# Deferred collection of the slot-table PSUM accumulators into the next batch, and reordered first expert weight loads

A Trainium2 kernel in raw Bass, reviewed for correctness before it was run.

## The reference

~~~python
import numpy as np
import jax
import jax.numpy as jnp
def _softmax(x, axis=-1):
    return jax.nn.softmax(x, axis=axis)
def _gelu(x):
    return jax.nn.gelu(x, approximate=True)
def _silu(x):
    return jax.nn.silu(x)
def _sigmoid(x):
    return jax.nn.sigmoid(x)
def _layernorm(x, axis=-1, eps=1e-05):
    m = jnp.mean(x, axis=axis, keepdims=True)
    v = jnp.var(x, axis=axis, keepdims=True)
    return (x - m) / jnp.sqrt(v + eps)
def _scatter_add(tgt, idx, src, axis=0):
    return tgt.at[idx].add(src)
def _segment_sum(src, seg, n):
    return jax.ops.segment_sum(src, seg, n)
kernel_name = 'mk_adaln_d1_jaxref_r4_df1b01'
def setup_inputs(seed: int=0):
    np.random.seed(seed)
    _w = jnp.asarray
    def _L0_attn_setup():
        import jax, jax.numpy as jnp
        import numpy as np
        B, T, C, H = (2, 512, 512, 16)
        HD = C // H
        BASE = 10000.0
        def _rope_tables(seq_len, d):
            p = jnp.arange(d // 2, dtype=jnp.float32)
            theta = jnp.power(BASE, -2.0 ** p / d)
            pos = jnp.arange(1, seq_len + 1, dtype=jnp.float32)[:, None]
            c = pos * theta
            ang = jnp.concatenate([c, c], axis=-1)
            return (jnp.cos(ang), jnp.sin(ang))
        def _rope(x):
            d = x.shape[-1]
            cos, sin = _rope_tables(x.shape[-2], d)
            half = d // 2
            x_rot = jnp.concatenate([-x[..., half:], x[..., :half]], axis=-1)
            return x * cos + x_rot * sin
        key = jax.random.key(seed)
        k1, k2, k3 = jax.random.split(key, 3)
        x = jax.random.normal(k1, (B, T, C), dtype=jnp.float32)
        Wqkv = jax.random.normal(k2, (3 * C, C), dtype=jnp.float32) * 0.02
        bqkv = jnp.zeros((3 * C,), dtype=jnp.float32)
        Wo = jax.random.normal(k3, (C, C), dtype=jnp.float32) * 0.02
        bo = jnp.zeros((C,), dtype=jnp.float32)
        return {'x': x, 'Wqkv': Wqkv, 'bqkv': bqkv, 'Wo': Wo, 'bo': bo}
    _L0_attn_in = _L0_attn_setup()
    def _L0_ffn_setup():
        import jax, jax.numpy as jnp
        import numpy as np
        NUM_EXPERTS = 128
        NUM_KEPT = 48
        TOP_K = 8
        HIDDEN = 512
        INTER = 192
        CAP = 192
        BATCH, SEQ = (2, 256)
        key = jax.random.key(seed)
        k1, k2, k3, k4 = jax.random.split(key, 4)
        hidden_states = jax.random.normal(k1, (BATCH, SEQ, HIDDEN), jnp.float32)
        gate_weight = jax.random.normal(k2, (NUM_EXPERTS, HIDDEN), jnp.float32) * 0.02
        gate_up_proj = jax.random.normal(k3, (NUM_KEPT, 2 * INTER, HIDDEN), jnp.float32) * 0.02
        down_proj = jax.random.normal(k4, (NUM_KEPT, HIDDEN, INTER), jnp.float32) * 0.02
        o2n = -np.ones(NUM_EXPERTS, np.int32)
        o2n[np.arange(NUM_KEPT) * 2] = np.arange(NUM_KEPT, dtype=np.int32)
        old_to_new = jnp.asarray(o2n)
        return {'hidden_states': hidden_states, 'gate_weight': gate_weight, 'gate_up_proj': gate_up_proj, 'down_proj': down_proj, 'old_to_new': old_to_new}
    _L0_ffn_in = _L0_ffn_setup()
    _L0_c = _w((lambda *s: np.random.randn(*s).astype(np.float32) * 0.05)(4, 512))
    _L0_wmod = _w((lambda *s: np.random.randn(*s).astype(np.float32) * 0.05)(512, 6 * 512) * 512 ** (-0.5))
    _d = {'L0_attn_x': _L0_attn_in['x'], 'L0_attn_Wqkv': _L0_attn_in['Wqkv'], 'L0_attn_bqkv': _L0_attn_in['bqkv'], 'L0_attn_Wo': _L0_attn_in['Wo'], 'L0_attn_bo': _L0_attn_in['bo'], 'L0_ffn_gate_weight': _L0_ffn_in['gate_weight'], 'L0_ffn_gate_up_proj': _L0_ffn_in['gate_up_proj'], 'L0_ffn_down_proj': _L0_ffn_in['down_proj'], 'L0_ffn_old_to_new': _L0_ffn_in['old_to_new'], 'L0_c': _L0_c, 'L0_wmod': _L0_wmod}
    _x0 = _d['L0_attn_x']
    _d['L0_attn_x'] = jax.random.normal(jax.random.fold_in(jax.random.key(seed), 1), (4, 2048, 512), dtype=_x0.dtype)
    del _x0
    return _d
def reference(L0_attn_x, L0_attn_Wqkv, L0_attn_bqkv, L0_attn_Wo, L0_attn_bo, L0_ffn_gate_weight, L0_ffn_gate_up_proj, L0_ffn_down_proj, L0_ffn_old_to_new, L0_c, L0_wmod):
    def _L0_attn_ref(x, Wqkv, bqkv, Wo, bo):
        import jax, jax.numpy as jnp
        import numpy as np
        B, T, C, H = (2, 512, 512, 16)
        HD = C // H
        BASE = 10000.0
        def _rope_tables(seq_len, d):
            p = jnp.arange(d // 2, dtype=jnp.float32)
            theta = jnp.power(BASE, -2.0 ** p / d)
            pos = jnp.arange(1, seq_len + 1, dtype=jnp.float32)[:, None]
            c = pos * theta
            ang = jnp.concatenate([c, c], axis=-1)
            return (jnp.cos(ang), jnp.sin(ang))
        def _rope(x):
            d = x.shape[-1]
            cos, sin = _rope_tables(x.shape[-2], d)
            half = d // 2
            x_rot = jnp.concatenate([-x[..., half:], x[..., :half]], axis=-1)
            return x * cos + x_rot * sin
        b, t, c = x.shape
        qkv = x @ Wqkv.T + bqkv
        q, k, v = jnp.split(qkv, 3, axis=-1)
        def to_heads(z):
            return z.reshape(b, t, H, HD).transpose(0, 2, 1, 3)
        q, k, v = (to_heads(q), to_heads(k), to_heads(v))
        q = _rope(q)
        k = _rope(k)
        scale = 1.0 / jnp.sqrt(jnp.float32(HD))
        att = jnp.einsum('bhqd,bhkd->bhqk', q, k) * scale
        causal = jnp.tril(jnp.ones((t, t), dtype=bool))
        att = jnp.where(causal, att, -jnp.inf)
        att = jax.nn.softmax(att, axis=-1)
        y = jnp.einsum('bhqk,bhkd->bhqd', att, v)
        y = y.transpose(0, 2, 1, 3).reshape(b, t, c)
        y = y @ Wo.T + bo
        return y
    def _L0_ffn_ref(hidden_states, gate_weight, gate_up_proj, down_proj, old_to_new):
        import jax, jax.numpy as jnp
        import numpy as np
        NUM_EXPERTS = 128
        NUM_KEPT = 48
        TOP_K = 8
        HIDDEN = 512
        INTER = 192
        CAP = 192
        BATCH, SEQ = (2, 256)
        B, S, H = hidden_states.shape
        x = hidden_states.reshape(-1, H)
        T = x.shape[0]
        logits = x @ gate_weight.T
        logits = jnp.where(old_to_new[None, :] == -1, -jnp.inf, logits)
        probs = jax.nn.softmax(logits.astype(jnp.float32), axis=-1).astype(logits.dtype)
        top_v, top_i = jax.lax.top_k(probs, TOP_K)
        top_v = top_v / jnp.sum(top_v, axis=-1, keepdims=True)
        sel_new = old_to_new[top_i]
        E = gate_up_proj.shape[0]
        flat_e = sel_new.reshape(-1)
        flat_w = top_v.reshape(-1)
        tok = jnp.repeat(jnp.arange(T), TOP_K)
        oh = (flat_e[:, None] == jnp.arange(E)[None, :]).astype(jnp.int32)
        pos = jnp.sum(jnp.cumsum(oh, axis=0) * oh, axis=-1) - 1
        valid = pos < CAP
        pos_c = jnp.where(valid, pos, CAP)
        xb = jnp.zeros((E, CAP + 1, H), x.dtype).at[flat_e, pos_c].set(x[tok])
        xb = xb[:, :CAP]
        gu = jnp.einsum('ech,eoh->eco', xb, gate_up_proj)
        g, u = jnp.split(gu, 2, axis=-1)
        h = jax.nn.silu(g) * u
        out = jnp.einsum('eci,ehi->ech', h, down_proj)
        y = out[flat_e, jnp.minimum(pos_c, CAP - 1)]
        w = flat_w * valid.astype(flat_w.dtype)
        final = jnp.zeros_like(x).at[tok].add(y * w[:, None])
        return final.reshape(B, S, H)
    x = L0_attn_x
    mod = (_silu(L0_c) @ L0_wmod).reshape(L0_c.shape[0], 6, 1, -1)
    sa, ca, ga, sb, cb, gb = (mod[:, 0], mod[:, 1], mod[:, 2], mod[:, 3], mod[:, 4], mod[:, 5])
    ga = (2 * (ga >= 0) - 1) * jnp.maximum(jnp.abs(ga), 0.25)
    gb = (2 * (gb >= 0) - 1) * jnp.maximum(jnp.abs(gb), 0.25)
    h = _layernorm(x, axis=-1) * (1 + ca) + sa
    x = x + ga * _L0_attn_ref(h, L0_attn_Wqkv, L0_attn_bqkv, L0_attn_Wo, L0_attn_bo)
    h = _layernorm(x, axis=-1) * (1 + cb) + sb
    x = x + gb * _L0_ffn_ref(h, L0_ffn_gate_weight, L0_ffn_gate_up_proj, L0_ffn_down_proj, L0_ffn_old_to_new)
    return x
_drawn_inputs = setup_inputs
def setup_inputs(seed=0):
    import zlib
    import numpy as np
    out = dict(_drawn_inputs(seed))
    spreads = {'L0_attn_bqkv': (0.0, 0.669), 'L0_attn_bo': (0.0, 0.331)}
    factors = {'L0_attn_Wqkv': 8.0,
     'L0_attn_Wo': 4.521,
     'L0_ffn_gate_weight': 8.0,
     'L0_ffn_gate_up_proj': 8.0,
     'L0_ffn_down_proj': 8.0}
    for name, (base, spread) in spreads.items():
        noise = np.random.default_rng([zlib.crc32(name.encode()), seed]).standard_normal(out[name].shape)
        drawn = base * np.exp(spread * noise) if base else spread * noise
        out[name] = jnp.asarray(drawn.astype(out[name].dtype))
    for name, factor in factors.items():
        out[name] = (out[name] * factor).astype(out[name].dtype)
    return out
~~~

## The kernel before

This version passed the check below.

Parts that the change does not touch are left out, as marked.

~~~python
from contextlib import ExitStack
import numpy as np
import concourse.bass as bass
from concourse import mybir
F32 = mybir.dt.float32
F32R = mybir.dt.float32r
BF16 = mybir.dt.bfloat16
I32 = mybir.dt.int32
ALU = mybir.AluOpType
ACT = mybir.ActivationFunctionType
AX = mybir.AxisListType
P = 128
NB, T, C, H, HD = 4, 2048, 512, 16, 32
KT = C // P
CH = 512
NCH = T // CH
TPC = CH // P
NT = T // P
GH = P // HD
NG = H // GH
NTOK = NB * T
NOLD, NEW, TOPK = 128, 48, 8
CAP, INTER = 192, 192
HALF = CAP // 2
GATE = C + NEW
ROW = GATE + C
NROW = NTOK + CAP
EPS = 1e-5
SCALE = float(HD) ** -0.5
NEG = -1e30
FLOOR = -104.0
TURN, HELD = 8, 4
BIG = 16384.0
SA, CA1, GA, SB, CB1, GB = range(6)
K_ID, K_NEG = 0, 128
K_I48, K_B16, K_P1, K_BD, K_DUM, K_T4, K_MH = 640, 704, 720, 721, 729, 745, 749
KEPT = 753
K_U, K_ONE, K_MT = KEPT, KEPT + 128, KEPT + 256
NK = 1265
ONE = 1
# ... lines 41 to 57 left out
def rope_tables():
# ... lines 59 to 64 left out
    return (np.tile(np.concatenate([cos, cos]), (GH, 1)),
            np.tile(np.concatenate([-sin, sin]), (GH, 1)))
def plan():
    return [(qb, c, min(CH, (qb + 1) * P - c * CH)) for qb in range(NT) for c in range(qb // TPC + 1)]
TILES = plan()
NTILE = len(TILES)
SHAPES = ((2, 2), (3, 2, 3), (3, 3, 3, 3), (3, 3, 3, 3, 2, 2))
ROUNDS = [(j, tuple(range(sum(shape[:r]), sum(shape[:r + 1])))) for j, shape in enumerate(SHAPES) for r in range(len(shape))]
NR = len(ROUNDS)
NPT, NSM, LAG = 12, 4, 3
N_JOIN = 2 * NCH - 1
NS1 = NS2 = 3
NCK = NCH * NG
# ... lines 78 to 83 left out
FIRST_ROUND = [min(r for r in range(NR) if ROUNDS[r][0] == j) for j in range(NCH)]
LAST_ROUND = [max(r for r in range(NR) if ROUNDS[r][0] == j) for j in range(NCH)]
LAST_USE = {(j, i): r for r, (j, ks) in enumerate(ROUNDS) for i in range(len(ks))}
N_SUM = sum(len(ks) - 1 for _, ks in ROUNDS)
SUMS = [sum(len(ks) - 1 for _, ks in ROUNDS[:r + 1]) for r in range(NR)]
ROUND_OF = {tile_at(j, k): r for r, (j, ks) in enumerate(ROUNDS) for k in ks}
# ... lines 90 to 117 left out
FIRST_HALF = sum(qb < NT // 2 for qb, _, _ in TILES)
LAST_CHUNK = sum(qb < NT - TPC for qb, _, _ in TILES) + 8
TILES_FROM = 2
FIRST_TILES_FROM = 4
OUT_AT = (10, 10, 11, 12, 13, 14, 15, 16)
# ... lines 123 to 176 left out
NV, NPT_B = NR * H, NTILE * H
def moved(nn):
    return 16 * sum(3 if m % NCH == 0 else 4 for m in range(nn % 2, nn + 1, 2))
STEPS = front() + stream()
USES = [step for step in STEPS if step[0] in ("max", "row")]
EMPTIED = {step: n + 1 for n, step in enumerate(step for step in STEPS if step[0] in ("max", "vproj"))}
FIRST = [step for step in STEPS if step[0] in ("turn", "proj", "vproj")]
N_USE, N_ROW, N_DVE, N_FIRST, N_V = len(USES), 2 * H, len(EMPTIED), len(FIRST), NT
N_QT = N_FIRST - N_V
NFB = 5
# ... lines 187 to 216 left out
TERMS = ((0, 0), (1, 0), (0, 1))
ROUTING = routing()
TURNED = [step for step in ROUTING if step[0] in ("turn", "back", "old", "place")]
N_TURNED = len(TURNED)
# ... lines 221 to 235 left out
def adaln_block(nc, x, wqkv, bqk, bv, wo, bo, cT, wmod, gwT, o2n_col, o2n_row, wgu, wdn, cos, sin, kst, out):
    with ExitStack() as ctx:
        sems = []
        def sem(name, bumped=True):
            s = ctx.enter_context(nc.semaphore(name))
# ... lines 241 to 243 left out
        def dram(name, shape, dt=F32):
            return nc.dram_tensor(name, shape, dt, kind="Internal").ap()
# ... lines 246 to 258 left out
        BASE = (nc.sbuf_base + 63) // 64 * 64
        K = place("consts", [P, KEPT], F32)
# ... lines 261 to 274 left out
        PHASE = at[0]
        QK = place("QK", [P, 2, 2, T], F32R)
        QK_END = at[0]
        V = place("V", [P, 2, NT, P], F32)
        V_END = at[0]
# ... lines 280 to 282 left out
        OD_AT = at[0]
        od = place("od", [P, 2, CH], F32)
        den = place("den", [P, T], F32)
        OT_AT = at[0]
        ot = place("ot", [P, T], F32)
        FRONT_AT = at[0]
# ... lines 289 to 293 left out
        C_END = at[0]
        cs = place("cs", [P, 2, 2, CH], F32)
        W_AT = at[0]
        W = place("W", [P, 2, KT, 3, NG * P], F32R)
# ... lines 298 to 305 left out
        SPARE_AT = at[0]
# ... lines 307 to 362 left out
        POS_AT = at[0]
# ... lines 364 to 385 left out
        X = place("X", [HALF, HELD, 2, ROW], F32)
        Wg = place("Wg", [P, HELD, KT, 2 * INTER], F32)
        Wd = place("Wd", [HALF, HELD, 2, C], F32)
        XT = place("XT", [P, 2, 2, 2, CAP], F32)
# ... lines 390 to 393 left out
        PS = ctx.enter_context(nc.psum_tensor("PS", [P, 8, 512], F32))
        S1 = [PS[:, 0], PS[:, 1], PS[:, 2]]
        S2 = [PS[:, 3], PS[:, 4], PS[:, 5]]
        O = [PS[:, 6], PS[:, 7]]
        FB = [PS[:, 3 + i] for i in range(NFB)]
# ... lines 399 to 506 left out
        ENGINES = 5
        LOADED = 6 * 16
# ... lines 509 to 534 left out
        def _(sp):
            for s in sems:
                sp.sem_inc(s, HELD if s is landed else ONE)
            for dst, src in ((K[:, :], kst[:, 0:KEPT]), (kset[:, :], kst[:, KEPT:NK]), (csT[:, :, :], cT), (wm[:, :, :], wmod),
                             (oc[:, :], o2n_col), (orow[:, :], o2n_row.partition_broadcast(P))):
# ... lines 540 to 561 left out
            for b in batches(sp):
# ... lines 563 to 687 left out
                        store_tokens(j + 1)
                    store_rows(j)
                if not last_batch(b):
                    wait_apart(sp, w_in, 16 * (b + 1) + 128)
                for i in range(2):
                    wait_apart(sp, x1_out[i], 32 * (b + 1))
                wait_apart(sp, h2_out, 64 * (b + 1))
                wait_apart(sp, g_out, 64 * (b + 1))
            meet(sp, 2 * NB + 1)
            def weights_of(ee, u):
                sp.dma_start(Wg[:, u % HELD], wgu[TURN * ee + u]).then_inc(we_in[u % HELD], 16)
                sp.dma_start(Wd[:, u % HELD], wdn[TURN * ee + u]).then_inc(we_in[u % HELD], 16)
            def list_of(ee, u):
                here = idxd[bass.ds(ee * (256 * TURN), 256 * TURN)].rearrange("(a e b) -> e a b", e=8, b=16)[u, 0:CAP // 16]
                for f in range(2):
                    own = slice(f * HALF // 16, (f + 1) * HALF // 16)
                    sp.dma_start(it[:, u, f:f + 1], here[own].rearrange("a (b o) -> a b o", o=1),
                                 allow_slow_non_contiguous=True).then_inc(it_in[u], 16)
            for u in range(HELD - 1):
                weights_of(0, u)
            wait_apart(sp, slots_sb, 1)
            sp.dma_start(idxd.rearrange("(g p b) -> p g b", g=6, p=P), sidx[:, :, :]).then_inc(slots_out, 16)
            wait_apart(sp, slots_out, 16)
            wait_apart(sp, gb_out, 16 * NB * H)
            for u in range(HELD):
                list_of(0, u)
            def ahead_of(ee, u, follow):
                if follow >= HELD - 1:
                    wait_apart(sp, d_ps, 2 * (TURN * ee + u))
                    weights_of(*later(ee, u, HELD - 1))
                if follow >= HELD:
                    wait_apart(sp, landed, TURN * ee + u)
                    ee, u = later(ee, u, HELD)
                    list_of(ee, u)
            per_expert(sp, ahead_of)
        @block.gpsimd
        def _(pool):
            nc.gpsimd.memset(zrow[:, :], 0.0).then_inc(zero_ready, 1)
            nc.gpsimd.memset(tot[:, :], 0.0)
            nc.gpsimd.memset(Racc[:, :, :], 0.0)
            pool.wait_ge(w_upper, ONE + 1)
            for k in range(KT):
                last = nc.gpsimd.tensor_tensor(W[:, 1, k], Wraw[:, k], W[:, 0, k], ALU.subtract)
            last.then_inc(w_lower, 1)
            def power(b, j):
# ... lines 733 to 740 left out
            for b in batches(pool):
# ... lines 742 to 745 left out
                def widen(j):
# ... lines 747 to 749 left out
                    else:
                        pool.wait_ge(c_in[j % 2], ONE + 32 * (b + 1))
                    nc.gpsimd.tensor_tensor(xc[:, j % 2], xc[:, j % 2], rows[:, 1:2].broadcast_to([P, TPC, C]), ALU.add).then_inc(xg_ready, 1)
                def join(g, j):
                    nn = NCH * (GH * g + GH - 1) + j
                    cols = slice(j * CH, (j + 1) * CH)
                    pool.wait_ge(o_moved[nn % 2], ONE + moved(NCH * H - 2 + nn % 2) * b + moved(nn))
                    nc.gpsimd.tensor_tensor(ot[:, cols], ot[:, cols], o1[:, cols], ALU.add).then_inc(joined, 1)
                    if j:
                        pool.wait_ge(joined, ONE + N_JOIN * (NG * b + g) + 2 * j)
                        nc.gpsimd.tensor_tensor(ot[:, cols], ot[:, cols], o2[:, cols], ALU.add).then_inc(joined, 1)
                def scale(g, j):
                    cols = slice(j * CH, (j + 1) * CH)
# ... lines 763 to 768 left out
                for step in STEPS:
# ... lines 770 to 803 left out
                    elif kind == "plus":
# ... lines 805 to 811 left out
                        for i in range(1, len(ks)):
                            first, _ = extent(j, ks[i])
                            total = Sm[:, at % NSM, first:CH]
                            if i == 2:
                                pool.wait_ge(sum_done, ONE + N_SUM * H * b + N_SUM * hh + SUMS[r] - 1)
                            nc.gpsimd.tensor_tensor(total, of[0][:, first:CH] if i == 1 else total, of[i][:, first:CH], ALU.add).then_inc(sum_done, 1)
                    elif kind == "join":
                        join(*step[1:])
# ... lines 820 to 824 left out
                for step in ROUTING:
# ... lines 826 to 836 left out
                    elif step[0] == "scale":
                        scale(*step[1:])
            meet(pool, 2 * NB + 1)
            def gather(ee, u):
                wait_apart(pool, it_in[u], 32 * (ee + 1))
                k = u % HELD
                for f in range(2):
                    pool.indirect_dma_start(X[:, k, f, :], None, table[:, :],
                                            bass.IndirectOffsetOnAxis(ap=it[:, u, f:f + 1], axis=0)).then_inc(xg_in[k], 16)
            def serve(ee, u, follow):
                e = TURN * ee + u
                for f in range(2):
                    wait_apart(pool, z_ready, 2 * e + f + 1)
                    pool.indirect_dma_start(out[:, :], bass.IndirectOffsetOnAxis(ap=it[:, u, f:f + 1], axis=0),
                                            z[:, u % HELD, f, :], None, compute_op=ALU.add).then_inc(scat, 16)
                if follow >= HELD:
                    gather(*later(ee, u, HELD))
                wait_apart(pool, scat, 32 * TURN * ee + 32 * u + 32)
                pool.sem_inc(landed, 1)
            for u in range(HELD):
                gather(0, u)
            per_expert(pool, serve)
            pool.wait_ge(scat, 32 * NEW)
        @block.scalar
        def _(act):
# ... lines 862 to 876 left out
            for b in batches(act):
                meet(act, 2 * b + 1)
                def norm(j):
# ... lines 880 to 882 left out
                    for t in range(TPC):
                        nc.scalar.activation(xn[:, t, :], x1[:, j % 2, t, :], ACT.Identity, bias=nmC[:, t:t + 1], scale=rsC[:, t:t + 1]).then_inc(xn_ready, 1)
                n0 = 0
                for step in STEPS:
                    kind = step[0]
                    if kind == "turn":
                        _, j, ct = step
                        act.wait_ge(turned, ONE + KT * NCH * b + KT * j + ct + 1)
                        nc.scalar.activation(hraw[:, j % 2, ct], FB[n0 % NFB], ACT.Identity,
                                             bias=modb[:, ct:ct + 1], scale=modb[:, KT + ct:KT + ct + 1]).then_inc(f_act, 1)
                        n0 += 1
                    elif kind == "upper":
                        _, j, ct = step
                        act.wait_ge(f_act, ONE + N_QT * b + taken_by(("turn", j, ct)))
                        nc.scalar.activation(hTu[:, j % 2, ct], hraw[:, j % 2, ct], ACT.Copy).then_inc(h_upper, 1)
                    elif kind == "proj":
                        _, n, i = step
                        act.wait_ge(projected, ONE + 2 * NCK * b + 2 * n + i + 1)
                        if n:
                            act.wait_ge(rope_mul, ONE + 2 * (NCK * b + n - 1))
                        nc.scalar.activation(qraw[:, n % 2, i], FB[n0 % NFB], ACT.Identity, bias=bqg[:, n % NG, i:i + 1]).then_inc(f_act, 1)
                        n0 += 1
                    elif kind == "vproj":
                        n0 += 1
                    elif kind == "high":
                        n = step[1]
# ... lines 909 to 938 left out
                for step in ROUTING:
# ... lines 940 to 969 left out
                    elif kind == "gate":
                        act.wait_ge(key_ready, ONE + ci + 1)
                        nc.scalar.activation(ex[:, :, :], key[:, :, :], ACT.Exp).then_inc(ex_ready, 1)
            meet(act, 2 * NB + 1)
            def xt_copy(ee, u):
                e = TURN * ee + u
# ... lines 976 to 993 left out
        def _(pe):
            mm = nc.tensor.matmul
            pe.wait_ge(cs_ready, ONE + 1)
            for m in range(6):
                for k in range(KT):
                    last = mm(PS[0:NB, m], csT[:, k, :], wm[:, k, m * C:(m + 1) * C], start=k == 0, stop=k == KT - 1)
                last.then_inc(mod_ps, 1)
            pe.wait_ge(mod_done, ONE + 1)
            for i in range(4 * KT):
                m, ct = (SA, CA1, SB, CB1)[i // KT], i % KT
                last = nc.tensor.transpose(PS[:, 6, i * NB:(i + 1) * NB], mods[:, m * C + ct * P:m * C + (ct + 1) * P], K[0:NB, K_ID:K_ID + NB])
            last.then_inc(modT_ps, 1)
            def lead_turns(b):
# ... lines 1007 to 1014 left out
            for b in batches(pe):
                meet(pe, 2 * b + 1)
                def rows_out(j, t):
# ... lines 1018 to 1027 left out
                    last.then_inc(y_ps, 1)
                n0, n1 = 0, 0
                for step in STEPS:
                    kind = step[0]
                    if kind in ("max", "row"):
                        if n1 >= NS1:
                            use = USES[n1 - NS1]
                            if use[0] == "row":
                                pe.wait_ge(mt_ready, ONE + N_ROW * b + 2 * use[1] + use[2] + 1)
                            else:
                                pe.wait_ge(s1_dve, ONE + N_DVE * b + EMPTIED[use])
                        s1 = S1[n1 % NS1]
                        n1 += 1
                    if kind in ("turn", "proj", "vproj"):
                        if n0 >= NFB:
                            use = FIRST[n0 - NFB]
                            if use[0] == "vproj":
                                pe.wait_ge(s1_dve, ONE + N_DVE * b + EMPTIED[use])
                            else:
                                pe.wait_ge(f_act, ONE + N_QT * b + taken_by(use))
                        bank = FB[n0 % NFB]
                        n0 += 1
                    if kind == "turn":
                        _, j, ct = step
                        pe.wait_ge(xhat_ready, ONE + TPC * (NCH * b + j + 1))
                        for t in range(TPC):
                            last = nc.tensor.transpose(bank[:, t * P:(t + 1) * P], xin[j % 2][:, t, ct * P:(ct + 1) * P], ident)
                        last.then_inc(turned, 1)
                    elif kind == "proj":
                        _, n, i = step
                        j, g = divmod(n, NG)
                        if n == 0 and i == 0:
                            pe.wait_ge(w_lower, ONE + 1)
                            pe.wait_ge(w_in, ONE + 16 * b + 128)
                        if g == 0 and i == 0:
                            pe.wait_ge(h_lower, ONE + KT * (NCH * b + j + 1))
                        for k in range(KT):
                            for w, h in TERMS:
                                last = mm(bank, W[:, w, k, i, g * P:(g + 1) * P], (hTu, hTl)[h][:, j % 2, k],
# ... lines 1067 to 1131 left out
                for step in ROUTING:
# ... lines 1133 to 1170 left out
                        last.then_inc(u_ready, 1)
                    elif kind == "new":
                        pe.wait_ge(u_act, ONE + copied(N_TURNED) * b + copied(TURNED.index(("old", j, 1)) + 1))
                        for t in range(TPC):
                            mm(PS[:, 4, t * 96:t * 96 + NEW], gT[:, t, :], Mold[:, :], start=True, stop=True)
                            last = mm(PS[:, 4, t * 96 + NEW:t * 96 + 96], mTb[:, t, :], Mbf[:, :], start=True, stop=True)
                        last.then_inc(n_ps, 1)
                    elif kind == "place":
                        pe.wait_ge(n_sb, ONE + ci + 1)
                        for t in range(TPC + 1):
                            o = bank[:, t * NEW:(t + 1) * NEW]
                            for i in range(t):
                                last = mm(o, onesbf[:, :], mN[:, i, :], start=i == 0, stop=t == TPC and i == t - 1)
                            if t < TPC:
                                last = mm(o, Ubf[:, :], mN[:, t, :], start=t == 0, stop=True)
                        last.then_inc(u_ready, 1)
                    elif kind == "slot":
                        if j == 0:
                            pe.wait_ge(r_sb, ONE + b)
                        for half in range(2):
                            pe.wait_ge(ab_ready, ONE + 2 * ci + half + 1)
                            for g in range(6):
                                for t in range(half * TPC // 2, (half + 1) * TPC // 2):
                                    last = mm(PS[:, 5 + g // 2, (g % 2) * 256:(g % 2 + 1) * 256],
                                              Aoh[:, t, g].rearrange("p a e -> p (a e)"),
                                              B2[:, t, g].rearrange("p v c -> p (v c)"),
                                              start=(j, g % 2, t) == (0, 0, 0), stop=(j, g % 2, t) == (NCH - 1, 1, TPC - 1))
                        last.then_inc(r_ps, 1)
            meet(pe, 2 * NB + 1)
            def turn(ee, u):
                e = TURN * ee + u
                pe.wait_ge(xg_in[u % HELD], 32 * (TURN // HELD * ee + u // HELD + 1))
                pe.wait_ge(xt_sb, ONE + 2 * e)
                for i in range(2):
                    for kk in range(2):
                        for f in range(2):
                            ct = 2 * i + kk
                            last = nc.tensor.transpose(PS[:, i, kk * CAP + f * HALF:kk * CAP + (f + 1) * HALF],
                                                       X[:, u % HELD, f, ct * P:(ct + 1) * P], K[0:HALF, K_ID:K_ID + HALF])
                    last.then_inc(xt_ps, 1)
            def gate_up(ee, u):
                e = TURN * ee + u
                pe.wait_ge(xt_sb, ONE + 2 * e + 2)
                pe.wait_ge(we_in[u % HELD], ONE + 32 * (TURN // HELD * ee + u // HELD + 1))
                banks = gate_up_banks(u)
                for i in range(2):
                    for q in range(2):
                        for k in range(KT):
                            o = (2 * i + q) * HALF
                            last = mm(banks[i][:, q, :], Wg[:, u % HELD, k, o:o + HALF], XT[:, u % 2, k // 2, k % 2, :],
                                      start=k == 0, stop=k == KT - 1)
                    last.then_inc(gu_ps, 1)
            def down(ee, u):
# ... lines 1224 to 1226 left out
                for f in range(2):
                    for q in range(2):
                        last = mm(PS[0:HALF, 6 + f, :], hb[:, u % 2, q, f * HALF:(f + 1) * HALF], Wd[:, u % HELD, q, :], start=q == 0, stop=q == 1)
                    last.then_inc(d_ps, 1)
            def expert(ee, u, follow):
# ... lines 1232 to 1241 left out
        def _(dve):
# ... lines 1243 to 1246 left out
            dve.wait_ge(silu_e, ONE + 1)
            pre.link(v.tensor_scalar(ce[:, :, :], ce[:, :, :], 1.0, None, ALU.add))
            pre.link(v.reciprocal(ce[:, :, :], ce[:, :, :]))
            v.tensor_tensor(csT[:, :, :], csT[:, :, :], ce[:, :, :], ALU.mult).then_inc(cs_ready, 1)
# ... lines 1251 to 1262 left out
            for m in range(6):
                dve.wait_ge(mod_ps, ONE + m + 1)
                dst = mods[:, m * C:(m + 1) * C]
                if m in (CA1, CB1):
                    pre.link(v.tensor_scalar(dst, PS[0:NB, m], 1.0, None, ALU.add))
                elif m in (GA, GB):
                    pre.link(v.tensor_scalar(sgn[:, :], PS[0:NB, m], 0.0, 2.0, ALU.is_ge, ALU.mult))
                    pre.link(v.tensor_scalar(sgn[:, :], sgn[:, :], 1.0, None, ALU.subtract))
                    pre.link(v.tensor_tensor(dst, PS[0:NB, m], sgn[:, :], ALU.mult))
                    pre.link(v.tensor_scalar(dst, dst, 0.25, None, ALU.max))
                    if m == GB:
# ... lines 1274 to 1276 left out
                else:
                    pre.link(v.tensor_copy(dst, PS[0:NB, m]))
            dve.wait_ge(modT_ps, ONE + 1)
            pre.link(v.tensor_copy(modc[:, :, :].rearrange("p b k -> p k b"), PS[:, 6, 0:4 * KT * NB].rearrange("p (k b) -> p k b", b=NB)))
            pre.end()
            a = Chain(dve, chA, 2)
            ck, cp = Chain(dve, chK, 8), Chain(dve, chP, 9)
            def spreads(b, j):
                ci = NCH * b + j
                a.begin(ci)
                dve.wait_ge(x_in[j % 2], ONE + 32 * b + 16 * (j // 2) + 16)
                for t in range(TPC):
                    last = v.bn_stats(stA[:, t, :], xin[j % 2][:, t, :])
                a.link(last, passed)
                for t in range(TPC):
                    last = v.bn_aggr(mvA[:, t, :], stA[:, t, :])
                a.link(last)
                v.tensor_scalar(rsA[:, :], mvA[:, :, 1], EPS, None, ALU.add).then_inc(var_ready, 1)
                a.end()
            def normalised(b, j):
                own = xin[j % 2]
                dve.wait_ge(rs_done, ONE + NCH * b + j + 1)
                for t in range(TPC):
                    v.tensor_scalar(own[:, t, :], own[:, t, :], mvA[:, t, 0:1], rsA[:, t:t + 1], ALU.subtract, ALU.mult).then_inc(xhat_ready, 1)
            def shifts(b):
                v.tensor_copy(modb[:, 0:2 * KT], modc[:, b, 0:2 * KT]).then_inc(modb_set, 1)
            shifts(0)
            spreads(0, 0)
            normalised(0, 0)
            for b in batches(dve):
                meet(dve, 2 * b + 1)
                v.tensor_copy(modb[:, 2 * KT:4 * KT], modc[:, b, 2 * KT:4 * KT])
                def residual(j, t):
                    ci = NCH * b + j
                    if j == 0 and t == 0:
                        dve.wait_ge(s2_ready, ONE + NPT_B * b + NTILE * (H - 1))
                    if t == 0:
                        dve.wait_ge(xg_ready, ONE + ci + 1)
                        dve.wait_ge(x1_out[j % 2], ONE + 32 * b + 16 * (j // 2))
                    dve.wait_ge(y_ps, ONE + TPC * ci + t + 1)
                    v.tensor_tensor(x1[:, j % 2, t, :], PS[:, t % 2], xc[:, j % 2, t, :], ALU.add).then_inc(y_used, 1)
                    wait_apart(dve, y_used, TPC * ci + t + 1)
                    v.bn_stats(stC[:, t, :], x1[:, j % 2, t, :]).then_inc(st_done, 1)
                def moments(j):
                    ci = NCH * b + j
                    wait_apart(dve, st_done, TPC * (ci + 1))
                    for t in range(TPC):
                        last = v.bn_aggr(mvC[:, t, :], stC[:, t, :])
                    last.then_inc(ag_done, 1)
                    dve.wait_ge(ag_done, ONE + ci + 1)
                    dve.wait_ge(xn_ready, ONE + TPC * ci)
                    v.tensor_scalar(rsC[:, :], mvC[:, :, 1], EPS, None, ALU.add).then_inc(varC_ready, 1)
                def shift(j):
                    ci = NCH * b + j
# ... lines 1331 to 1337 left out
                swap = list(range(HD // 2, HD)) + list(range(HD // 2))
                n0, n1 = 0, 0
                for step in STEPS:
                    kind = step[0]
# ... lines 1342 to 1345 left out
                    elif kind in ("turn", "proj"):
                        n0 += 1
                    elif kind == "vproj":
                        _, j, t = step
# ... lines 1350 to 1352 left out
                        if t == 0:
                            dve.wait_ge(v_out[j % 2], ONE + 32 * (NCH // 2 * b + j // 2))
                        v.tensor_tensor(vst[j % 2][:, t], FB[n0 % NFB], bvg[:, :], ALU.add).then_inc(s1_dve, 1)
                        n0 += 1
                    elif kind == "shuffle":
                        n = step[1]
# ... lines 1359 to 1361 left out
                    elif kind == "sum":
                        n = step[1]
                        dve.wait_ge(rope_mul, ONE + 2 * (NCK * b + n + 1))
                        v.tensor_tensor(t1[:, n % 2], t1[:, n % 2], qs[:, :, :], ALU.add).then_inc(rope_add, 1)
                    elif kind == "split":
                        n = step[1]
# ... lines 1368 to 1370 left out
                    elif kind == "max":
# ... lines 1372 to 1377 left out
                        if cc == qb // TPC:
                            v.tensor_tensor_reduce(out=s1[:, 0:w], in0=s1[:, 0:w], in1=K[:, K_NEG + CH - w:K_NEG + CH],
                                                   scale=1.0, scalar=-3e38, op0=ALU.add, op1=ALU.max,
                                                   accum_out=part[:, qb, cc:cc + 1]).then_inc(s1_dve, 1)
                        else:
# ... lines 1383 to 1404 left out
                def gates(j):
# ... lines 1406 to 1408 left out
                    ck.link(v.tensor_tensor(key[:, :, :], PS[:, 4].rearrange("p (t e) -> p t e", t=TPC),
                                           negb[:, :].unsqueeze(1).broadcast_to([P, TPC, NOLD]), ALU.add))
                    ck.link(v.reduce_max(lmx[:, :], key[:, :, :], AX.X))
                    v.tensor_tensor(key[:, :, :], key[:, :, :], lmx[:, :].unsqueeze(2).broadcast_to([P, TPC, NOLD]), ALU.subtract).then_inc(key_ready, 1)
# ... lines 1413 to 1436 left out
                def positions(j):
# ... lines 1438 to 1443 left out
                    cp.link(v.tensor_tensor(pos[:, :, :], bank[:, 0:TPC * NEW].rearrange("p (t e) -> p t e", t=TPC),
                                           tot[:, :].unsqueeze(1).broadcast_to([P, TPC, NEW]), ALU.add))
                    cp.link(v.tensor_tensor(tot[:, :], tot[:, :], bank[:, TPC * NEW:(TPC + 1) * NEW], ALU.add))
                    dve.sem_inc(u_dve, 1)
                    cp.link(v.scalar_tensor_tensor(pos[:, :, :], mN[:, :, :], -BIG, pos[:, :, :], ALU.mult, ALU.add))
                    cp.link(v.tensor_scalar(posi[:, :, :], pos[:, :, :], BIG, None, ALU.add))
                    v.tensor_scalar(lo[:, :, :], posi[:, :, :], 15, None, ALU.bitwise_and).then_inc(pos_ready, 1)
                    cp.link(v.tensor_scalar(hi[:, :, :], posi[:, :, :], 4, None, ALU.logical_shift_right))
                    dve.wait_ge(pos_ready, ONE + ci + 1)
                    v.tensor_copy(hib[:, :, :], hi[:, :, :])
                    cp.link(v.tensor_copy(lob[:, :, :], lo[:, :, :]))
                    dve.wait_ge(r_ps, ONE + ci)
                    table_of = sixteen[:, :, :].unsqueeze(1).broadcast_to([P, 6 * TPC // 2, 16, 8])
                    for half in range(2):
                        own = slice(half * TPC // 2, (half + 1) * TPC // 2)
                        v.tensor_tensor(Aoh[:, own].rearrange("p t g a e -> p (t g) a e"),
                                        hib[:, own, :].rearrange("p t (g e) -> p (t g) e", e=8).unsqueeze(2).broadcast_to([P, 6 * TPC // 2, 16, 8]),
                                        table_of, ALU.is_equal)
                        cp.link(v.tensor_tensor(B1[:, own].rearrange("p t g (a e) -> p (t g) a e", e=8),
                                                lob[:, own, :].rearrange("p t (g e) -> p (t g) e", e=8).unsqueeze(2).broadcast_to([P, 6 * TPC // 2, 16, 8]),
                                                table_of, ALU.is_equal))
                        v.tensor_scalar(B2[:, own, :, 0, :].rearrange("p t g c -> p (t g) c"), B1[:, own].rearrange("p t g c -> p (t g) c"), K[:, K_P1:K_P1 + 1], None, ALU.mult)
                        for t in range(own.start, own.stop):
                            last = v.tensor_scalar(B2[:, t, :, 1, :], B1[:, t, :, :], tcol[:, t:t + 1], None, ALU.mult)
                        last.then_inc(ab_ready, 1)
                    dve.wait_ge(ab_ready, ONE + 2 * ci + 2)
                    cp.link(v.tensor_scalar(tcol[:, :], tcol[:, :], float(TPC), None, ALU.add))
                    cp.end()
                def collect(j):
                    ci = NCH * b + j
                    if j < NCH - 1:
                        return
                    dve.wait_ge(r_ps, ONE + ci + 1)
                    v.tensor_tensor(Racc[:, :, :].rearrange("p (b g) c -> p b (g c)", g=2), Racc[:, :, :].rearrange("p (b g) c -> p b (g c)", g=2),
                                    PS[:, 5:8], ALU.add).then_inc(r_sb, 1)
                    dve.wait_ge(r_sb, ONE + b + 1)
                for step in ROUTING:
                    kind, j = step[:2]
                    if kind == "out":
                        residual(j, step[2])
                    elif kind == "inverse":
                        inverse(*step[1:])
                    elif kind == "stat":
                        moments(j)
                    elif kind == "norm":
                        shift(j)
                    elif kind == "gate":
                        gates(j)
                    elif kind == "lead_stat":
                        if not last_batch(b):
                            shifts(b + 1)
                            spreads(b + 1, 0)
                    elif kind == "lead_xhat":
                        if not last_batch(b):
                            normalised(b + 1, 0)
                    elif kind == "new":
                        renumbered(j)
                    elif kind == "place":
                        positions(j)
                    elif kind == "slot":
                        collect(j)
            meet(dve, 2 * NB + 1)
            d = Chain(dve, chD, 7)
            d.begin(0)
            d.link(v.tensor_tensor(Rd[:, :, :, :, :].rearrange("p g v b e -> p (g v) b e"),
                                   Racc[:, :, :].rearrange("p g (v b e) -> p (g v) b e", v=2, e=8),
                                   K[:, K_BD:K_BD + 8].unsqueeze(1).unsqueeze(1).broadcast_to([P, 12, 16, 8]), ALU.mult))
            d.link(v.reduce_sum(slot[:, :, :, :].rearrange("p g v b -> p (g v) b"),
                                Rd[:, :, :, :, :].rearrange("p g v b e -> p (g v) b e"), AX.X))
            d.link(v.scalar_tensor_tensor(tok1[:, :, :], slot[:, :, 1, :], float(P), slot[:, :, 0, :], ALU.mult, ALU.add))
            d.link(v.tensor_scalar(emp[:, :, :], tok1[:, :, :], 0.0, None, ALU.is_equal))
            d.link(v.tensor_tensor(emp[:, :, :], emp[:, :, :], K[:, K_DUM:K_DUM + 16].unsqueeze(1).broadcast_to([P, 6, 16]), ALU.mult))
            d.link(v.tensor_tensor(tok1[:, :, :], tok1[:, :, :], emp[:, :, :], ALU.add))
            d.link(v.tensor_scalar(sidx[:, :, :], tok1[:, :, :], 1.0, None, ALU.subtract))
            dve.sem_inc(slots_sb, 1)
            d.end()
            ch = Chain(dve, chE, 3)
            def hidden(ee, u):
                e = TURN * ee + u
# ... lines 1523 to 1525 left out
                dve.wait_ge(e_ready, ONE + e + 1)
                ch.link(v.tensor_scalar(t, t, 1.0, None, ALU.add))
                ch.link(v.reciprocal(t, t))
                ch.link(v.tensor_tensor(t, t, g2, ALU.mult))
# ... lines 1530 to 1532 left out
            def scaled(ee, u):
                e = TURN * ee + u
                k = u % HELD
                dve.wait_ge(xg_in[k], 32 * (TURN // HELD * ee + u // HELD + 1))
                v.tensor_copy(wv[:, u % 2, :], X[:, k, :, bass.ds(C + TURN * ee + u, 1)].rearrange("p f o -> p (f o)")).then_inc(wv_ready, 1)
                dve.wait_ge(wv_ready, ONE + e + 1)
# ... lines 1539 to 1548 left out
_INS = ("x", "wqkv", "bqk", "bv", "wo", "bo", "cT", "wmod", "gwT", "o2n_col", "o2n_row", "wgu", "wdn", "cos", "sin", "kst")
def laid_out(L0_attn_x, L0_attn_Wqkv, L0_attn_bqkv, L0_attn_Wo, L0_attn_bo, L0_ffn_gate_weight, L0_ffn_gate_up_proj,
             L0_ffn_down_proj, L0_ffn_old_to_new, L0_c, L0_wmod):
    def rows_first(w, n):
        return w.reshape(-1, P, n).transpose(1, 0, 2)
    w3 = np.asarray(L0_attn_Wqkv).reshape(3, NG, P, KT, P)
    b3 = np.asarray(L0_attn_bqkv).reshape(3, NG, P)
# ... lines 1556 to 1558 left out
    a = {
        "x": np.asarray(L0_attn_x).reshape(NB, NCH, CH, C),
        "wqkv": w3.transpose(1, 4, 3, 0, 2).reshape(NG, P, KT, 3 * P),
        "bqk": b3[:2].transpose(1, 2, 0),
        "bv": b3[2],
        "wo": rows_first(np.asarray(L0_attn_Wo).T, C),
        "bo": np.asarray(L0_attn_bo),
        "cT": rows_first(np.asarray(L0_c).T, NB),
        "wmod": rows_first(np.asarray(L0_wmod), 6 * C),
        "gwT": rows_first(np.asarray(L0_ffn_gate_weight).T, NOLD),
# ... lines 1569 to 1573 left out
    }
    return {k: np.ascontiguousarray(v) for k, v in a.items()}
def kernel(**inputs):
    from concourse import bacc
# ... lines 1578 to 1580 left out
    args = [nc.dram_tensor(n, arrays[n].shape, mybir.dt.from_np(arrays[n].dtype), kind="ExternalInput").ap() for n in _INS]
    out = nc.dram_tensor("out", (NROW, C), F32, kind="ExternalOutput").ap()
    adaln_block(nc, *args, out)
    r = run_bass_kernel_spmd(nc, [arrays], core_ids=[0])
    return r.results[0]["out"][:NTOK].reshape(NB, T, C)
~~~

## The change

The slot matmuls of a batch accumulate in PSUM banks 5 to 7, and VectorE adds those banks into `Racc`. The change takes that add off the tail of routing: `collect(b)` now runs at the start of batch `b` and gathers the previous batch's banks, with a final `collect(NB)` after the loop. TensorE waits on `r_sb` before its first use of bank 5 in a batch. On the sync queue, expert 0's weights go first, then the slot lists, then the weights of experts 1 and 2, so that the first gathers start sooner.

~~~diff
--- before.py
+++ after.py
@@ -702,16 +702,17 @@
                 for f in range(2):
                     own = slice(f * HALF // 16, (f + 1) * HALF // 16)
                     sp.dma_start(it[:, u, f:f + 1], here[own].rearrange("a (b o) -> a b o", o=1),
                                  allow_slow_non_contiguous=True).then_inc(it_in[u], 16)
-            for u in range(HELD - 1):
-                weights_of(0, u)
+            weights_of(0, 0)
             wait_apart(sp, slots_sb, 1)
             sp.dma_start(idxd.rearrange("(g p b) -> p g b", g=6, p=P), sidx[:, :, :]).then_inc(slots_out, 16)
             wait_apart(sp, slots_out, 16)
             wait_apart(sp, gb_out, 16 * NB * H)
             for u in range(HELD):
                 list_of(0, u)
+            for u in range(1, HELD - 1):
+                weights_of(0, u)
             def ahead_of(ee, u, follow):
                 if follow >= HELD - 1:
                     wait_apart(sp, d_ps, 2 * (TURN * ee + u))
                     weights_of(*later(ee, u, HELD - 1))
@@ -1044,8 +1045,10 @@
                             if use[0] == "vproj":
                                 pe.wait_ge(s1_dve, ONE + N_DVE * b + EMPTIED[use])
                             else:
                                 pe.wait_ge(f_act, ONE + N_QT * b + taken_by(use))
+                        if n0 == 2:
+                            pe.wait_ge(r_sb, ONE + b + 1)
                         bank = FB[n0 % NFB]
                         n0 += 1
                     if kind == "turn":
                         _, j, ct = step
@@ -1185,9 +1188,9 @@
                                 last = mm(o, Ubf[:, :], mN[:, t, :], start=t == 0, stop=True)
                         last.then_inc(u_ready, 1)
                     elif kind == "slot":
                         if j == 0:
-                            pe.wait_ge(r_sb, ONE + b)
+                            pe.wait_ge(r_sb, ONE + b + 1)
                         for half in range(2):
                             pe.wait_ge(ab_ready, ONE + 2 * ci + half + 1)
                             for g in range(6):
                                 for t in range(half * TPC // 2, (half + 1) * TPC // 2):
@@ -1297,16 +1300,21 @@
                 own = xin[j % 2]
                 dve.wait_ge(rs_done, ONE + NCH * b + j + 1)
                 for t in range(TPC):
                     v.tensor_scalar(own[:, t, :], own[:, t, :], mvA[:, t, 0:1], rsA[:, t:t + 1], ALU.subtract, ALU.mult).then_inc(xhat_ready, 1)
+            def collect(b):
+                dve.wait_ge(r_ps, ONE + NCH * b)
+                v.tensor_tensor(Racc[:, :, :].rearrange("p (b g) c -> p b (g c)", g=2), Racc[:, :, :].rearrange("p (b g) c -> p b (g c)", g=2),
+                                PS[:, 5:8], ALU.add).then_inc(r_sb, 1)
             def shifts(b):
                 v.tensor_copy(modb[:, 0:2 * KT], modc[:, b, 0:2 * KT]).then_inc(modb_set, 1)
             shifts(0)
             spreads(0, 0)
             normalised(0, 0)
             for b in batches(dve):
                 meet(dve, 2 * b + 1)
                 v.tensor_copy(modb[:, 2 * KT:4 * KT], modc[:, b, 2 * KT:4 * KT])
+                collect(b)
                 def residual(j, t):
                     ci = NCH * b + j
                     if j == 0 and t == 0:
                         dve.wait_ge(s2_ready, ONE + NPT_B * b + NTILE * (H - 1))
@@ -1468,16 +1476,8 @@
                         last.then_inc(ab_ready, 1)
                     dve.wait_ge(ab_ready, ONE + 2 * ci + 2)
                     cp.link(v.tensor_scalar(tcol[:, :], tcol[:, :], float(TPC), None, ALU.add))
                     cp.end()
-                def collect(j):
-                    ci = NCH * b + j
-                    if j < NCH - 1:
-                        return
-                    dve.wait_ge(r_ps, ONE + ci + 1)
-                    v.tensor_tensor(Racc[:, :, :].rearrange("p (b g) c -> p b (g c)", g=2), Racc[:, :, :].rearrange("p (b g) c -> p b (g c)", g=2),
-                                    PS[:, 5:8], ALU.add).then_inc(r_sb, 1)
-                    dve.wait_ge(r_sb, ONE + b + 1)
                 for step in ROUTING:
                     kind, j = step[:2]
                     if kind == "out":
                         residual(j, step[2])
@@ -1499,10 +1499,10 @@
                     elif kind == "new":
                         renumbered(j)
                     elif kind == "place":
                         positions(j)
-                    elif kind == "slot":
-                        collect(j)
+            collect(NB)
+            dve.wait_ge(r_sb, ONE + NB + 1)
             meet(dve, 2 * NB + 1)
             d = Chain(dve, chD, 7)
             d.begin(0)
             d.link(v.tensor_tensor(Rd[:, :, :, :, :].rearrange("p g v b e -> p (g v) b e"),
~~~

## The check

The check is the build for the chip, then a run in the instruction-level simulator with its race detector on. The run must end, and the outputs must be finite and agree with the reference within bounds. The ways it can end:

A. it passes
B. a data race: two accesses to the same memory (SBUF, PSUM or DRAM) that nothing orders, a PSUM bank conflict among them
C. a semaphore race: a wait that different increments can meet, or an increment or clear that is not ordered with a wait and can change what the wait sees
D. deadlock or hang: instructions wait on each other for ever, whether the build finds the cycle, the simulator stops, or the run times out
E. NaN or inf turns up in an output or on the way
F. wrong values: finite, but they differ from the reference by more than the check allows
G. a read of memory that was never written or still holds another tile's data, or an access out of bounds
H. the build refuses the kernel: no space, an operand or instruction that the hardware rules do not allow, or a check of the builder such as low-precision accumulation
I. the chip stops the program with an error

## The review, before the run

**Least trusted: the first `collect`.** `collect(b)` runs unconditionally after `meet(dve, 2 * b + 1)`. At b = 0 its wait is `r_ps >= ONE + NCH * 0` = 1, which the initial `sem_inc` already meets. It then adds `PS[:, 5:8]`, 128 partitions by 1536 columns, into `Racc`, before any slot matmul has run.

Contents of those banks at that point:
- Bank 5 has only `PS[0:NB, 5]` from the modulation matmul with m = 5, so partitions 4 to 127 are unwritten.
- Bank 6 has the transposes in `PS[:, 6, 0:4 * KT * NB]`, columns 0 to 63. Columns 64 to 511 are unwritten.
- Bank 7 has no writer in the shown preamble.

`FB` reaches bank 7 only at n0 = 4, and PE is held at n0 = 2 until this add is done. The simulator holds NaN in never-written memory, so `Racc` becomes NaN on the first trip.

Nothing removes it. The only zeroing, `nc.gpsimd.memset(Racc[:, :, :], 0.0)`, precedes the loop. Later collects add to NaN, and the `K_BD` mask is a multiply, so 0 × NaN stays NaN in `Rd`, `slot` and `tok1`.

A hidden earlier zeroing of PSUM would not save it. The `CA1` transposes leave values near 1 in bank 6, columns 16 to 31. After the modT copy, the DVE code up to `collect(0)` is fully shown and clears nothing. Those values would shift token numbers by whole units.

The slot matmul's start flag does not help, because it comes after this read. The Trainium skill's PSUM page adds that a starting matmul clears only status bits, and that nothing resets the data at kernel start. The old code read these banks only after `r_ps` had reached the end of a batch.

**Semaphore counts.** `r_ps` rises once per slot step, NCH = 4 per batch, so `ONE + NCH * b` means all earlier batches are complete. `r_sb` reaches ONE + b + 1 after `collect(b)`. Both PE waits ask for exactly that, and `collect(NB)` ends at ONE + NB + 1, which DVE waits for. Consistent.

**Deadlock.** Before `collect(b)`, DVE needs only the meeting and the previous batch's `r_ps`. PE's wait at n0 = 2 comes after the same meeting. No cycle.

**Bank reuse.** `FB[n0 % NFB]` gives banks 3 and 4 for n0 = 0 and 1, and bank 5 at n0 = 2. Later `FB`, `S2` and `O` uses follow the wait in PE program order. The slot matmuls repeat the wait. `lead_turns` is hidden; if it wrote bank 5 or 6 after the last slot, it would overwrite uncollected sums.

**`Racc` on one engine.** `collect(b + 1)` reads what `collect(b)` wrote. The order runs through `r_sb` to PE and back through `r_ps`, so dropping the local wait is safe.

**`Racc` memset against `collect(0)`.** The memset has no increment of its own, and the first meeting stands between them. The body of `meet` is hidden, so a small race risk remains.

**Sync queue.** `we_in[u]` still gets 32 per slot for u = 0, 1, 2, and `it_in[u]` also gets 32. `ahead_of` loads slot 3 as before. Only issue order changes. Safe.

**Shapes and legality.** The collect instruction is unchanged, with one PSUM input and matching 3 × 512 views. Safe.

E leads because NaN appears at the first add. G is the same fault reported as an uninitialised read, or as wild gather indices. F would apply if the banks held finite leftovers.

A 3%, B 6%, C 1%, D 2%, E 61%, F 9%, G 16%, H 1%, I 1%

Forecast: E

## The result

The version read memory that it had not written, or went out of bounds.

~~~text
RuntimeError: Attempt to read data for psum tensor PS (id: 1) accessed memory that's partially uninitialized
~~~

## The repair

A later version passed the same check. Against the failing version:

~~~diff
--- before.py
+++ after.py
@@ -1276,18 +1276,19 @@
                     if m == GB:
                         v.tensor_tensor(dst, dst, sgn[:, :], ALU.mult).then_inc(mod_done, 1)
                     else:
                         pre.link(v.tensor_tensor(dst, dst, sgn[:, :], ALU.mult))
                 else:
                     pre.link(v.tensor_copy(dst, PS[0:NB, m]))
             dve.wait_ge(modT_ps, ONE + 1)
             pre.link(v.tensor_copy(modc[:, :, :].rearrange("p b k -> p k b"), PS[:, 6, 0:4 * KT * NB].rearrange("p (k b) -> p k b", b=NB)))
             pre.end()
+            v.memset(PS[:, 5:8], 0.0)
             a = Chain(dve, chA, 2)
             ck, cp = Chain(dve, chK, 8), Chain(dve, chP, 9)
             def spreads(b, j):
                 ci = NCH * b + j
                 a.begin(ci)
                 dve.wait_ge(x_in[j % 2], ONE + 32 * b + 16 * (j // 2) + 16)
                 for t in range(TPC):
                     last = v.bn_stats(stA[:, t, :], xin[j % 2][:, t, :])
                 a.link(last, passed)
~~~

## Why

**The fault.** The change moves the add of PSUM banks 5 to 7 into `Racc` from the end of a batch's routing to the start of the next batch. It calls it with no condition: `collect(b)` stands right after `meet(dve, 2 * b + 1)` and the `modb` copy. On the first trip, b = 0, there is no previous batch to collect.

The wait does not stop it. `dve.wait_ge(r_ps, ONE + NCH * b)` asks for 1 at b = 0, which is the value `sp.sem_inc(s, HELD if s is landed else ONE)` gives before any slot matmul. The add then reads `PS[:, 5:8]`, all 128 partitions by 3 × 512 columns.

In the code shown, the earlier writers of those banks are two. The modulation matmul with m = 5 writes `PS[0:NB, 5]`, which is 4 partitions of bank 5. The 16 transposes write 16 × NB = 64 columns of bank 6.

Bank 7 has no earlier writer shown. Inside the batch loop PE cannot have filled the rest through `FB`: n0 = 0 and 1 take banks 3 and 4, and at n0 = 2 it waits for `r_sb` to reach `ONE + b + 1`, which only `collect(b)` supplies. So the operand is part written and part not, as in "accessed memory that's partially uninitialized". The simulator refused the read, so no NaN reached `Racc`.

The old `collect(j)` returned early unless j was NCH − 1 and then waited for `ONE + ci + 1`, after the batch's last slot matmuls. By then the slot matmuls had written all three banks: six values of g, two to a bank, 256 columns each.

**The repair.** Its one new line is `v.memset(PS[:, 5:8], 0.0)`. It stands after the `modc` copy and `pre.end()`, before the batch loop, on the engine that later runs `collect(0)`. It covers exactly the range that the add reads.

It is a cure, not a silencer. `Racc` was set to zero by GpSimd, and adding zero keeps it so; without the memset the sum would have started from leftovers. The place matters too. Bank 6, columns 16 to 31 and 48 to 63, holds the transposed `CA1` and `CB1` rows, which carry the added 1.0. A clear before those transposes would have made every byte written and still let them into `Racc`.

It does not disturb the later sums. At the start of each batch's accumulation the slot matmuls for which `start=(j, g % 2, t) == (0, 0, 0)` holds clear the written bits of their banks, so the first slot matmul on either half of a bank overwrites what the bank holds.

The rest of the change stands untouched in the version that passed: both PE waits on `r_sb`, the final `collect(NB)` with its wait, and the new order of `weights_of` and `list_of`. None of them caused the failure.

**Not settled.** The message names the tensor `PS` but neither the instruction nor the bank. That it was the first `collect` follows from the code and from the range of the repair. What `lead_turns` writes, and when it is first called, is in lines left out, so these banks may have held other leftovers by then.

## On a chip

Yes, it would do harm on a chip: the add would take in whatever the banks hold, and by the code shown those include this kernel's own `CA1` and `CB1` values near 1 in bank 6, which would enter token numbers through `slot` and `tok1`. The Trainium skill's PSUM page says that PSUM data persists across kernels in one process, so the unwritten parts would hold a previous kernel's data, or 0.0 in the first kernel of a fresh process. No chip run is shown.

## The review in hindsight

The review found the cause and chose another letter. It named `collect` at b = 0, showed that its wait is met from the start, and listed how little of banks 5 to 7 had been written. It then went on: "The simulator holds NaN in never-written memory, so `Racc` becomes NaN on the first trip."

That step assumed that the read would be let through and the NaN would travel. It was not checked whether the simulator refuses a PSUM read of bytes that were never written, and the run shows that it does. The review's own closing line called G "the same fault reported as an uninitialised read" and gave it 16%. The code could not settle this choice; it depends on the tool. But the access is the earlier event of the two, and that spoke for G.

The point that an earlier zeroing would not be enough was right, and it agrees with where the repair puts its memset. The checks of the semaphore counts and of the sync queue also held: those lines stayed as they were in the version that passed.

## What to carry to other kernels

When a drain step is moved from the end of one trip to the start of the next, work out the first trip with numbers: its wait may be met by the initial semaphore value, and its source may have no writer yet. If that trip is skipped, check that the increments other engines wait for, here `r_sb`, are still given. If the source is cleared instead, check that the clear covers the whole range the step reads and comes after the last earlier use of those banks, since leftovers from a prologue can be as harmful as unwritten bytes. In this run the simulator refused a read of PSUM that was only partly written, before a NaN could reach an output.
